# A change to a kernel

A Trainium2 kernel in raw Bass. Each change is traced through the code before it is run; then its result is given, and at the end why.

## The inputs

From the reference program:

~~~python
kernel_name = 'mk_seq_postln_d4_jaxref_r8_6eb67b'
~~~

The reference program's inputs, by name, type and shape:

~~~text
L0_attn_x: float32 [16, 256, 128]
L0_attn_Wq: float32 [128, 128]
L0_attn_bq: float32 [128]
L0_attn_Wk: float32 [128, 128]
L0_attn_bk: float32 [128]
L0_attn_Wv: float32 [128, 128]
L0_attn_bv: float32 [128]
L0_attn_Wo: float32 [128, 128]
L0_attn_bo: float32 [128]
L0_ffn_router_w: float32 [128, 8]
L0_ffn_w1: float32 [8, 128, 512]
L0_ffn_b1: float32 [8, 512]
L0_ffn_w2: float32 [8, 512, 128]
L0_ffn_b2: float32 [8, 128]
L1_attn_W: float32 [384, 128]
L1_attn_b: float32 [384]
L1_ffn_W_r: float32 [128, 128]
L1_ffn_W_k: float32 [128, 128]
L1_ffn_W_v: float32 [128, 128]
L1_ffn_mu_r: float32 [128]
L1_ffn_mu_k: float32 [128]
L2_attn_Wq: float32 [128, 128]
L2_attn_Wk: float32 [128, 128]
L2_attn_Wv: float32 [128, 128]
L2_attn_Wo: float32 [128, 128]
L2_ffn_W_r: float32 [128, 128]
L2_ffn_W_k: float32 [128, 128]
L2_ffn_W_v: float32 [128, 128]
L2_ffn_mu_r: float32 [128]
L2_ffn_mu_k: float32 [128]
L3_attn_W_q: float32 [128, 64]
L3_attn_W_k: float32 [128, 64]
L3_attn_W_v: float32 [128, 64]
L3_attn_W_o: float32 [64, 128]
L3_ffn_gate_w: float32 [16, 128]
L3_ffn_w1: float32 [16, 128, 512]
L3_ffn_w2: float32 [16, 512, 128]
~~~

## The kernel

This version passes the check below. Parts that the changes do not touch are left out, as marked.

~~~python
from contextlib import ExitStack
import numpy as np
import concourse.bass as bass
from concourse import mybir
P = 128
D = 128
SEQS = 16
S = 256
TILES = SEQS * S // P
HEADS = 16
DH = D // HEADS
SLOTS = 4
EPS = 1e-5
E0 = 8
F = 512
FC = F // P
CAP0 = SEQS * S
ROOM0 = CAP0 + S
GROUPS0 = 2 * SEQS + E0 - 1
E3 = 16
CAP3 = 320
# ... lines 22 to 33 left out
class Seq:
    def __init__(self, n, slot, least, turn):
        self.n, self.slot, self.least, self.turn = n, slot, least, turn
    def back(self, k):
        return self.n - (k if isinstance(self.n, int) else min(k, self.least))
def sweep(eng, lags, step, n=SEQS, lead=0):
    def peeled(s):
        step(lambda k: Seq(s - k, (s - k) % SLOTS, s - k, (s - k) // SLOTS) if 0 <= s - k < n else None)
    first = lags - 1 + lead
    full = n - first
    for s in range(first):
        peeled(s)
    with eng.Fori(0, full // SLOTS) as i:
        for c in range(SLOTS):
            s0 = first + c
            step(lambda k: Seq(SLOTS * i + (s0 - k), (s0 - k) % SLOTS, s0 - k,
                               i + (s0 - k) // SLOTS))
    for s in range(first + full // SLOTS * SLOTS, n + lags - 1):
        peeled(s)
def wait(eng, sem, n):
    if isinstance(n, int) and n <= 0:
        return
    eng.wait_ge(sem, n)
# ... lines 57 to 64 stand in the diff
        def sem(name):
            return ctx.enter_context(nc.semaphore(name))
        xg = sb("xg", [P, TILES, D])
        wm = sb("wm", [P, len(MATS), D])
        cv = sb("cv", [P, len(COLS)])
        row1 = sb("row1", [1, len(ROWS) * D])
        rowb = sb("rowb", [P, len(ROWS), D])
        ident = sb("ident", [P, P])
# ... lines 73 to 86 left out
        zero_col = sb("zero_col", [P, 1])
        EM = max(E0, E3)
        NG = GROUPS0 + 1
        LD = 64
        rw0 = sb("rw0", [P, E0])
        rw3 = sb("rw3", [P, E3])
# ... lines 93 to 95 left out
        iota_g = sb("iota_g", [P, NG])
        base0 = sb("base0", [P, 2, E0])
        base3 = sb("base3", [P, 2, E3])
# ... lines 99 to 101 left out
        zt = sb("zt", [P, CAP3])
# ... lines 103 to 119 left out
        scr = nc.dram_tensor("scr", (SLOTS, 2, 3, P, S), BF16).ap()
        def psum(name, shape, dt=F32):
            return ctx.enter_context(nc.psum_tensor(name, shape, dt))
        p0 = psum("p0", [P, 512])
# ... lines 124 to 127 left out
        passed = sem("passed")
# ... lines 129 to 182 left out
        def load_x(sp, q, done, normed):
            sp.wait_ge(ln_x, 2 * normed) if normed else sp.wait_ge(x_in, 16)
            wait_apart(sp, xt_ps, done + q.back(3), passed)
            sp.dma_start(xs[q.slot][:, :, :], xg[:, bass.ds(2 * q.n, 2), :]).then_inc(x_loaded[q.slot], 16)
        def transpose_x(pe, q, done):
            pe.wait_ge(x_loaded[q.slot], 16 * (done // SLOTS + q.turn + 1))
            pe.transpose(p0[:, 0:P], xs[q.slot][:, 0, :], ident[:, :])
            pe.transpose(p0[:, P:S], xs[q.slot][:, 1, :], ident[:, :]).then_inc(xt_ps, 1)
        def copy_xt(act, q, done):
            act.wait_ge(xt_ps, done + q.n + 1)
            nc.scalar.copy(xt[q.slot][:, 1:1 + S], p0[:, 0:S]).then_inc(xt_sb, 1)
        def norm_stats(dve, q, done):
# ... lines 195 to 197 left out
            for t in range(2):
                wait_apart(dve, ln_st, 2 * (done + q.n) + 1 + t, passed)
                nc.vector.bn_aggr(mv[q.slot][:, t, :], st[q.slot][:, t, :]).then_inc(ln_mv, 1)
        def norm_rstd(pool, q, done):
            wait_apart(pool, ln_mv, 2 * (done + q.n + 1), passed)
# ... lines 203 to 213 left out
        def heads_sync(sp, a, g, n):
            def step(at):
                if (q := at(0)):
                    load_x(sp, q, g, n)
                if (q := at(2)):
                    sp.wait_ge(mt_sb, a + q.n + 1)
                    for t in range(2):
                        sp.dma_start(qs[q.slot][48:51, :, t * P:t * P + P],
                                     mt[q.slot % 2][48 * t:48 * t + 48, :]).then_inc(mrows[q.slot], 16)
                if (q := at(0)):
                    sp.wait_ge(part3, a + q.n + 1)
                    for i in range(2):
                        sp.dma_start(scr[q.slot, i].rearrange("t p k -> p t k"),
                                     parts[q.slot % 2][:, :, i, :]).then_inc(to_scr, 16)
                    wait_apart(sp, to_scr, 32 * (a + q.n + 1), passed)
                    wait_apart(sp, ts_ps, 8 * (a + q.back(3)), passed)
                    for i, stack, lists in ((0, qs, ((0, 3), (0, 2), (0, 1))),
                                            (1, ks, ((0, 1), (0, 1), (0, 1), (1, 2), (1, 2), (2, 3)))):
                        at_row = 0
                        for lo, hi in lists:
                            src = scr[q.slot, i, lo:hi].rearrange("t (d h) k -> (t d) h k", h=HEADS)
                            sp.dma_start(stack[q.slot][at_row:at_row + 8 * (hi - lo), :, :],
                                         src).then_inc(stacked[q.slot], 16)
                            at_row += 8 * (hi - lo)
            sweep(sp, 5, step)
        def heads_tensor(pe, a, g, causal, layer):
            def scores_t(q, j):
                b, kt = j // 2, j % 2
                pe.wait_ge(stacked[q.slot], SPLITS * (a // SLOTS + q.turn + 1))
                pe.wait_ge(mrows[q.slot], 32 * (a // SLOTS + q.turn + 1))
                wait(pe, e_sb, 8 * (a + q.n) + j)
                for i in range(4):
                    h = 4 * b + i
                    dst = pt[:, i // 2, (i % 2) * S:(i % 2) * S + S]
# ... lines 248 to 258 left out
            def scores_m(q, j):
                b, qt = j // 2, j % 2
                if j == 0:
                    pe.wait_ge(stacked[q.slot], SPLITS * (a // SLOTS + q.turn + 1))
                wait(pe, ms_max, 8 * (a + q.n) + j)
                for i in range(4):
                    h = 4 * b + i
                    dst = pm[:, i // 2, (i % 2) * S:(i % 2) * S + S]
# ... lines 267 to 290 left out
            def step(at):
                for j in range(8):
# ... lines 293 to 298 left out
                    if j == 0:
                        if (q := at(0)):
                            wait(pe, v_sb, 2 * (a + q.n))
                            wait(pe, ont_sb, a + q.back(3))
                            transpose_x(pe, q, g)
                        if (q := at(2)):
                            wait(pe, res_sb, n_of(layer) + q.back(1))
                            if at(1):
                                pe.wait_ge(qk_sb, 2 * (a + at(1).n + 1))
                            wait_apart(pe, m_parts, 4 * (a + q.n + 1), passed)
# ... lines 309 to 311 left out
                    if j == 1 and (q := at(0)):
# ... lines 313 to 318 left out
                        wait(pe, res_sb, n_of(layer) + q.back(3))
# ... lines 320 to 353 left out
        def heads_scalar(act, a, g, causal):
# ... lines 355 to 361 left out
            def step(at):
                for j in range(8):
# ... lines 364 to 372 left out
                    if j == 0 and (q := at(2)):
                        act.wait_ge(mt_ps, a + q.n + 1)
                        wait(act, ts_ps, 8 * (a + q.back(1)))
                        nc.scalar.copy(mt[q.slot % 2][:, :], p1[0:96, :].bitcast(BF16)[:, 0:P]).then_inc(mt_sb, 1)
                    if j == 2 and (q := at(0)):
                        act.wait_ge(qk_sb, 2 * (a + q.n + 1))
                        wait(act, to_scr, 32 * (a + q.back(1)))
# ... lines 380 to 383 left out
                    if j == 6 and (q := at(3)):
                        act.wait_ge(ont_ps, a + q.n + 1)
                        wait(act, y_ps, a + q.back(1))
                        nc.scalar.copy(ont[q.slot % 2][:, :], p0[:, 0:S]).then_inc(ont_sb, 1)
            sweep(act, 5, step)
        def heads_vector(dve, a, n, causal, layer):
            def row_max(q, j):
                b, qt = j // 2, j % 2
                dve.wait_ge(ms_ps, 8 * (a + q.n) + j + 1)
                if j == 0:
                    wait(dve, m_parts, 4 * (a + q.back(1)))
# ... lines 395 to 398 left out
            def step(at):
                for j in range(8):
                    if (q := at(1)):
                        row_max(q, j)
                    if j == 0 and (q := at(4)):
                        dve.wait_ge(y_ps, a + q.n + 1)
                        wait(dve, ln_x, 2 * (n + q.back(3)))
# ... lines 406 to 410 left out
                        else:
                            nc.vector.tensor_tensor(res[q.slot][:, :, :], y,
                                                    xg[:, bass.ds(2 * q.n, 2), :], ALU.add).then_inc(res_sb, 1)
                        norm_stats(dve, q, n)
                    if j == 1 and (q := at(0)):
                        dve.wait_ge(qk_ps, a + q.n + 1)
                        wait(dve, part3, a + q.back(1))
# ... lines 418 to 428 left out
                        for t in range(2):
                            v = p0[:, t * P:t * P + P].rearrange("p (h d) -> p h d", h=HEADS)
                            dst = va[q.slot][:, t, :, 0:DH]
# ... lines 432 to 434 left out
                            else:
                                nc.vector.tensor_copy(dst, v).then_inc(v_sb, 1)
# ... lines 437 to 457 left out
                if (q := at(1)):
# ... lines 459 to 461 left out
                    wait(dve, mt_ps, a + q.back(1))
# ... lines 463 to 473 left out
        def heads_pool(pool, a, n, layer):
            def step(at):
                if (q := at(4)):
                    norm_rstd(pool, q, n)
                if (q := at(0)):
                    s = q.slot % 2
                    pool.wait_ge(part1, a + q.n + 1)
                    nc.gpsimd.tensor_tensor(rem[s][:, :, :], qk[s][:, :, :], parts[s][:, 0, :, :],
                                            ALU.subtract).then_inc(rest1, 1)
                    pool.wait_ge(part2, a + q.n + 1)
                    nc.gpsimd.tensor_tensor(parts[s][:, 2, :, :], rem[s][:, :, :], parts[s][:, 1, :, :],
                                            ALU.subtract).then_inc(part3, 1)
                if layer == 0 and (q := at(3)):
                    pool.wait_ge(x_in, 16)
                    pool.wait_ge(rows_sb, len(ROWS))
                    wait(pool, res_sb, q.back(3))
                    for t in range(2):
                        ins = nc.gpsimd.tensor_tensor(xb[q.slot][:, t:t + 1, :], xg[:, bass.ds(2 * q.n + t, 1), :],
                                                      row("bo0").unsqueeze(1), ALU.add)
                    ins.then_inc(xb_sb, 1)
            sweep(pool, 5, step)
        pt0, pt1, pm0, pm1, po0, po1 = (b[:, i, :] for b in (pt, pm, po) for i in range(2))
# ... lines 496 to 541 left out
        def single_scalar(act, g):
            def step(at):
                if (q := at(0)):
                    copy_xt(act, q, g)
                if (q := at(1)):
                    s = q.slot % 2
                    act.wait_ge(s1_nb, q.n + 1)
                    wait(act, y1_ps, q.back(1))
                    for t in range(2):
                        nc.scalar.activation(e1[s][:, t, :], pt1[:, t * S:t * S + S], ACT.Exp,
                                             bias=nb1[s][:, t:t + 1], scale=1.0 / D,
                                             accum_out=sum1[s][:, t:t + 1]).then_inc(e1_sb, 1)
            sweep(act, 4, step)
        def single_vector(dve, n):
            def step(at):
# ... lines 557 to 566 left out
                if (q := at(0)):
# ... lines 568 to 572 left out
                    wait(dve, vn_sb, 2 * (q.back(1)))
# ... lines 574 to 589 left out
        def add_x(dve, q, bank):
            nc.vector.tensor_tensor(res[q.slot][:, :, :], bank[:, 0:S].rearrange("p (t d) -> p t d", t=2),
                                    xg[:, bass.ds(2 * q.n, 2), :], ALU.add).then_inc(res_sb, 1)
# ... lines 593 to 602 left out
            def step(at):
                if (q := at(1)):
                    s = q.slot % 2
                    pe.wait_ge(mix_sb, 2 * (a + q.n + 1))
                    wait(pe, r_sb, a + q.n)
                    for t in range(2):
                        last = pe.matmul(p1[:, t * P:t * P + P], mix[s][:, 0, t * P:t * P + P], mat(f"r{layer}"),
                                         start=True, stop=True)
                    last.then_inc(r_ps, 1)
                    wait(pe, kr_sb, a + q.n)
                    pe.matmul(pt0[:, 0:S], mat(f"m{layer}"), mix[s][:, 1, :], start=True, stop=True).then_inc(k_ps, 1)
                if (q := at(0)):
                    wait(pe, xt_sb, g + q.n)
                    transpose_x(pe, q, g)
                if (q := at(2)):
                    pe.wait_ge(ka_sb, a + q.n + 1)
                    wait(pe, gv_sb, a + q.n)
                    for t in range(2):
                        last = pe.matmul(pt1[:, t * P:t * P + P], ka[q.slot % 2][:, t * P:t * P + P],
                                         mat(f"w{layer}"), start=True, stop=True)
                    last.then_inc(vf_ps, 1)
            sweep(pe, 4, step)
        def mixing_scalar(act, a, g):
            def step(at):
                if (q := at(0)):
                    copy_xt(act, q, g)
                if (q := at(1)):
                    act.wait_ge(r_ps, a + q.n + 1)
                    nc.scalar.activation(rs[q.slot][:, :, :], p1[:, 0:S].rearrange("p (t d) -> p t d", t=2),
                                         ACT.Sigmoid).then_inc(r_sb, 1)
                    act.wait_ge(k_ps, a + q.n + 1)
                    wait(act, ka_sb, a + q.back(1))
                    nc.scalar.activation(kr[q.slot % 2][:, :], pt0[:, 0:S], ACT.Relu).then_inc(kr_sb, 1)
            sweep(act, 4, step)
        def mixing_vector(dve, a, g, n, layer):
            def step(at):
                if (q := at(3)):
                    norm_apply(dve, q, n)
                if (q := at(0)):
                    s = q.slot % 2
                    dve.wait_ge(xt_sb, g + q.n + 1)
                    wait(dve, k_ps, a + q.back(1))
# ... lines 645 to 663 left out
        def mixing_pool(pool, a, n):
            def step(at):
                if (q := at(1)):
                    s = q.slot % 2
                    pool.wait_ge(kr_sb, a + q.n + 1)
                    wait(pool, vf_ps, a + q.back(1))
                    nc.gpsimd.tensor_tensor(ka[s][:, :], kr[s][:, :], kr[s][:, :], ALU.mult).then_inc(ka_sb, 1)
                if (q := at(2)):
                    norm_rstd(pool, q, n)
            sweep(pool, 4, step)
        def norm_pool(pool, n, lags, lag):
            def step(at):
                if (q := at(lag)):
                    norm_rstd(pool, q, n)
# ... lines 678 to 698 left out
        def linear_tensor(pe, g, n):
            def step(at):
                if (q := at(2)):
# ... lines 702 to 707 left out
                    pe.matmul(po0[:, LD:2 * LD], am[s][:, 2, :], k1, start=False, stop=True).then_inc(o3_ps, 1)
# ... lines 709 to 725 left out
                if (q := at(2)):
# ... lines 727 to 729 left out
                    pe.transpose(po1[:, 0:P], o3[q.slot % 2][:, :, :].rearrange("p t d -> p (t d)"),
                                 ident[:, :]).then_inc(ot3_ps, 1)
                if (q := at(0)):
# ... lines 733 to 736 left out
                    pe.matmul(p0[0:LD, S:2 * S], wl[:, 2, :], xq, start=True, stop=True).then_inc(t3_ps, 1)
# ... lines 738 to 751 left out
        def linear_scalar(act, g):
            def step(at):
                if (q := at(0)):
                    copy_xt(act, q, g)
                if (q := at(2)):
                    act.wait_ge(ot3_ps, q.n + 1)
                    wait(act, y3_ps, q.back(1))
                    nc.scalar.copy(ot3[q.slot % 2][:, :], po1[:, 0:P]).then_inc(ot3_sb, 1)
                if (q := at(0)):
                    s = q.slot % 2
                    act.wait_ge(t3_ps, q.n + 1)
                    wait(act, a3_ps, q.back(1))
                    nc.scalar.copy(vt3[s][:, :], p0[0:LD, S:2 * S]).then_inc(vt3_sb, 1)
                    act.wait_ge(low_sb, 2 * q.n + 1)
                    wait(act, tok_sb, q.back(1))
                    nc.scalar.activation(elt[s][:, :], lowt[s][:, :], ACT.Exp).then_inc(el_sb, 1)
                    act.wait_ge(low_sb, 2 * q.n + 2)
                    nc.scalar.activation(el[s][:, :], low[s][:, :], ACT.Exp).then_inc(el_sb, 1)
            sweep(act, 4, step)
        def linear_vector(dve, n):
            def step(at):
# ... lines 773 to 796 left out
                if (q := at(0)):
                    s = q.slot % 2
                    dve.wait_ge(t3_ps, q.n + 1)
                    wait(dve, el_sb, 2 * (q.back(1)))
# ... lines 801 to 818 left out
        def load_x_routed(sp, g, n, before, each):
            def step(at):
                if (q := at(0)):
                    wait_apart(sp, scattered[q.slot], before // SLOTS + each * q.turn, passed)
                    load_x(sp, q, g, n)
            sweep(sp, 3, step)
        def load_x_only(sp, lags, g, n):
            def step(at):
                if (q := at(0)):
                    load_x(sp, q, g, n)
# ... lines 829 to 844 left out
        xs0 = nc.dram_tensor("sorted0", (E0 * ROOM0 + 8 * S, D), F32).ap()
        ys0 = nc.dram_tensor("result0", (NG * S, D), F32).ap()
        xs3 = nc.dram_tensor("sorted3", (E3 * CAP3 + SEQS * S, D), F32).ap()
        ys3 = nc.dram_tensor("result3", (E3 * CAP3, D), F32).ap()
# ... lines 849 to 853 left out
        gap_sb, eg_sb, wt_sb, place_sb, zeroed = (sem(s) for s in (
# ... lines 855 to 857 left out
            def step(at):
                if (q := at(0)):
                    wait(pe, xt_sb, g + q.n)
                    transpose_x(pe, q, g)
                if (q := at(1)):
                    pe.wait_ge(sel_sb, a + q.n + 1)
                    pe.wait_ge(seen_sb, a // SEQS + a + q.n + 1)
                    wait(pe, rank_sb, a + q.n)
                    s = sel[q.slot]
                    pe.matmul(pt0[:, 0:E], upto16[:, :], s[:, 0, 0:E], start=True, stop=False)
                    pe.matmul(pt0[:, 0:E], ones16[:, :], seen[q.slot][:, 0:E], start=False, stop=True)
                    pe.matmul(pt0[:, E:2 * E], upto16[:, :], s[:, 1, 0:E], start=True, stop=False)
                    pe.matmul(pt0[:, E:2 * E], ones16[:, :], s[:, 0, 0:E], start=False, stop=False)
                    pe.matmul(pt0[:, E:2 * E], ones16[:, :], seen[q.slot][:, 0:E], start=False,
                              stop=True).then_inc(rank_ps, 1)
                if (q := at(0)):
                    pe.wait_ge(xt_sb, g + q.n + 1)
                    wait(pe, lg_sb, a + q.n)
                    for t in range(2):
                        last = pe.matmul(p1[:, t * E:t * E + E], xt[q.slot][:, 1 + t * P:1 + t * P + P], rw[:, :],
                                         start=True, stop=True)
                    last.then_inc(lg_ps, 1)
            sweep(pe, 3, step)
        def route_scalar(act, a, g, E):
            def step(at):
                if (q := at(0)):
                    copy_xt(act, q, g)
                if (q := at(1)):
                    s = q.slot % 2
                    act.wait_ge(gap_sb, 2 * (a + q.n + 1))
                    nc.scalar.activation(eg[s][:, :, 0:E], gap[s][:, :, 0:E], ACT.Exp).then_inc(eg_sb, 1)
            sweep(act, 3, step)
        def route_vector(dve, a, E, choices, base):
            nc.vector.memset(seen[0][:, :], 0.0).then_inc(seen_sb, 1)
            def step(at):
                if (q := at(0)):
# ... lines 894 to 897 left out
                    wait_apart(dve, lg_sb, k + 1, passed)
                    for t in range(2):
                        nc.vector.max(top[s][:, t, :], lg[s][:, t, 0:E]).then_inc(top_sb, 1)
                    for t in range(2):
                        wait_apart(dve, top_sb, 2 * k + 1 + t, passed)
# ... lines 903 to 921 left out
                if (q := at(1)):
# ... lines 923 to 934 left out
                    if choices == 2:
# ... lines 936 to 944 left out
                        wait(dve, scattered[q.slot], 64 * q.turn)
# ... lines 946 to 960 left out
                        nc.vector.tensor_tensor(weight[:, bass.ds(2 * q.n, 2), 1:2], e2.unsqueeze(2),
                                                weight[:, bass.ds(2 * q.n, 2), 0:1], ALU.mult).then_inc(wt_sb, 1)
                    else:
# ... lines 964 to 974 left out
                        nc.vector.tensor_scalar(keep, pl[s][:, 0, :], float(CAP3), None, ALU.is_le).then_inc(wt_sb, 1)
# ... lines 976 to 985 left out
                        dve.wait_ge(scattered[q.slot], 64 * (SEQS // SLOTS) + 32 * q.turn)
# ... lines 987 to 999 left out
        def route_pool(pool, a, choices, rows):
            def step(at):
                if (q := at(2)):
                    wait_apart(pool, place_sb, a + q.n + 1, passed)
                    for i in range(choices):
                        for t in range(2):
                            pool.indirect_dma_start(
                                out=rows, out_offset=bass.IndirectOffsetOnAxis(ap=place[q.slot][:, i, t:t + 1], axis=0),
                                in_=xs[q.slot][:, t, :], in_offset=None).then_inc(scattered[q.slot], 16)
# ... lines 1009 to 1013 left out
        grp = sb("grp", [P, E0])
        cum = sb("cum", [P, E0])
        past = sb("past", [P, NG, E0])
        spent = sb("spent", [P, NG, E0])
        g_e = sb("g_e", [P, NG])
        g_b = sb("g_b", [P, NG])
        g_j = sb("g_j", [P, NG])
        g_o = sb("g_o", [P, NG])
        g_exp = sb("g_exp", [P, NG], I32)
        g_off = sb("g_off", [P, NG], I32)
        delta = sb("delta", [P, E0])
        ends = sb("ends", [P, E0])
        place_f = sb("place_f", [P, 2 * TILES])
        shift = sb("shift", [P, 2 * TILES, E0])
# ... lines 1028 to 1031 left out
        def list_tensor(pe):
            pe.wait_ge(seen_sb, SEQS + 1)
            pe.wait_ge(lg_sb, SEQS)
            pe.matmul(p1[:, 0:E0], ones16[:, :], seen[0][:, 0:E0], start=True, stop=True).then_inc(count_ps, 1)
        def list_vector(dve):
# ... lines 1037 to 1043 left out
            chain(v.tensor_copy(count_i[:, :], p1[:, 0:E0]))
            chain(v.tensor_scalar(count_f[:, :], p1[:, 0:E0], float(S - 1), None, ALU.add))
# ... lines 1046 to 1048 left out
            chain(v.tensor_tensor_scan(cum[:, :], ones[:, 0:E0], grp[:, :], 0.0, ALU.mult, ALU.add))
            chain(v.tensor_tensor(past[:, :, :], cum[:, :].unsqueeze(1).to_broadcast([P, NG, E0]),
                                  iota_g[:, :].unsqueeze(2).to_broadcast([P, NG, E0]), ALU.is_le))
            chain(v.tensor_reduce(g_e[:, :], past[:, :, :], AX.X, ALU.add))
            chain(v.tensor_tensor(spent[:, :, :], past[:, :, :], grp[:, :].unsqueeze(1).to_broadcast([P, NG, E0]),
# ... lines 1054 to 1059 left out
            chain(v.tensor_scalar(g_j[:, :], g_e[:, :], float(E0 - 1), None, ALU.min))
# ... lines 1061 to 1063 left out
            chain(v.tensor_scalar(ends[:, :], iota_e[:, 0:E0], float(ROOM0), float(ROOM0), ALU.mult, ALU.add))
            flat = places[:, :, :].rearrange("p t c -> p (t c)")
            wide = [P, 2 * TILES, E0]
# ... lines 1067 to 1070 left out
            chain(v.tensor_reduce(moved[:, :], shift[:, :, :], AX.X, ALU.add))
            chain(v.tensor_tensor(flat, place_f[:, :], moved[:, :], ALU.add))
        def list_sync(sp):
            sp.wait_ge(list_sb, LIST)
            for s in scattered:
                sp.wait_ge(s, 64 * SEQS // SLOTS)
            for e in range(E0):
# ... lines 1078 to 1172 stand in the diff
            hb = [pt0, pt1, pm0, pm1]
            def step(at):
                if (q := at(1)):
                    wait(act, yt_ps, a + q.back(1))
# ... lines 1177 to 1186 stand in the diff
                    wait(dve, he_ps, 4 * (a + q.back(1)))
                    nc.vector.tensor_copy(xet[q.slot % 2][:, 0:T], p0[:, 0:T]).then_inc(xet_sb, 1)
                if (q := at(2)):
# ... lines 1190 to 1212 stand in the diff
        part = [sb(f"part{i}", [P, 2, D]) for i in range(2)]
        row_at, wrow_sb, part_sb = (sem(s) for s in ("row_at", "wrow_sb", "part_sb"))
        gathered = [sem(f"gathered{i}") for i in range(SLOTS)]
        def gather_pool(pool, a, n, choices, rows, outs_done, got):
            for s in grp_out:
                pool.wait_ge(s, outs_done // SLOTS)
            def step(at):
                if (q := at(3)):
                    norm_rstd(pool, q, n)
                if (q := at(1)):
                    pool.wait_ge(row_at, a + q.n + 1)
                    wait_apart(pool, res_sb, n + q.back(3), passed)
                    for t in range(2):
                        for i in range(choices):
                            pool.indirect_dma_start(
                                out=yr[q.slot][:, t, i, :], out_offset=None, in_=rows,
                                in_offset=bass.IndirectOffsetOnAxis(ap=at_row[q.slot][:, t, i:i + 1], axis=0)
                            ).then_inc(gathered[q.slot], 16)
            sweep(pool, 5, step)
        def gather_vector(dve, a, n, choices, got):
            def step(at):
                if (q := at(4)):
                    norm_apply(dve, q, n)
                if (q := at(0)):
                    wait(dve, gathered[q.slot], got // SLOTS + 32 * choices * q.turn)
                    nc.vector.tensor_copy(at_row[q.slot][:, :, 0:choices],
                                          places[:, bass.ds(2 * q.n, 2), 0:choices]).then_inc(row_at, 1)
                    nc.vector.tensor_copy(wrow[q.slot][:, :, 0:choices],
                                          weight[:, bass.ds(2 * q.n, 2), 0:choices]).then_inc(wrow_sb, 1)
                if (q := at(2)):
                    dve.wait_ge(wrow_sb, a + q.n + 1)
                    dve.wait_ge(gathered[q.slot], got // SLOTS + 32 * choices * (q.turn + 1))
                    src = xg[:, bass.ds(2 * q.n, 2), :]
                    if choices == 2:
                        for t in range(2):
                            nc.vector.scalar_tensor_tensor(part[q.slot % 2][:, t:t + 1, :], yr[q.slot][:, t, 0:1, :],
                                                           wrow[q.slot][:, t, 0:1], src[:, t:t + 1, :],
                                                           ALU.mult, ALU.add).then_inc(part_sb, 1)
                        dve.wait_ge(part_sb, 2 * (q.n + 1))
                        src = part[q.slot % 2][:, :, :]
                    for t in range(2):
                        last = nc.vector.scalar_tensor_tensor(res[q.slot][:, t:t + 1, :],
                                                              yr[q.slot][:, t, choices - 1:choices, :],
                                                              wrow[q.slot][:, t, choices - 1:choices],
                                                              src[:, t:t + 1, :], ALU.mult, ALU.add)
                    last.then_inc(res_sb, 1)
                    norm_stats(dve, q, n)
            sweep(dve, 5, step)
        def store_out(sp, n):
            def step(at):
                if (q := at(4)):
                    sp.wait_ge(ln_x, 2 * (n + q.n + 1))
                    sp.dma_start(out[bass.ds(2 * q.n, 2)].rearrange("t p d -> p t d"),
                                 xg[:, bass.ds(2 * q.n, 2), :]).then_inc(out_done, 16)
            sweep(sp, 5, step)
            sp.wait_ge(out_done, 16 * SEQS)
        N = SEQS
# ... lines 1270 to 1272 left out
        def _(sp):
            sp.dma_start(xg[:, :, :], x.rearrange("t p d -> p t d")).then_inc(x_in, 16)
            sp.dma_start(wm[:, :, :], mats.rearrange("p (m d) -> p m d", d=D)).then_inc(w_in, 16)
            sp.dma_start(cv[:, :], cols).then_inc(w_in, 16)
            sp.dma_start(row1[:, :], rows).then_inc(w_in, 16)
            sp.dma_start(rw0[:, :], router0).then_inc(w_in, 16)
            sp.dma_start(rw3[:, :], gate).then_inc(w_in, 16)
            sp.dma_start(wl[:, :, :], w_l3.rearrange("p (m d) -> p m d", d=LD)).then_inc(w_in, 16)
            for t in range(2):
                sp.dma_start(wo[t * LD:t * LD + LD, :], wo_l3).then_inc(w_in, 16)
            sp.wait_ge(consts, CONSTS)
            sp.dma_start(xs3[0:E3 * CAP3, :].rearrange("n d -> (n d)").rearrange("(e p k) -> p e k", p=P, e=E3),
                         zt[:, :].unsqueeze(1).to_broadcast([P, E3, CAP3])).then_inc(zeroed, 16)
            sp.dma_start(xs0[E0 * ROOM0:E0 * ROOM0 + 8 * S, :].rearrange("(e p r) d -> p e (r d)", p=P, e=8),
                         zt[:, 0:2 * D].unsqueeze(1).to_broadcast([P, 8, 2 * D])).then_inc(zeroed, 16)
            heads_sync(sp, 0, 0, 0)
            load_x_routed(sp, N, N, 0, 64)
            list_sync(sp)
            experts_sync(sp, 0, True)
            load_x_only(sp, 4, 2 * N, 2 * N)
            load_x_only(sp, 4, 3 * N, 3 * N)
            heads_sync(sp, N, 4 * N, 4 * N)
            load_x_only(sp, 4, 5 * N, 5 * N)
            load_x_only(sp, 4, 6 * N, 6 * N)
            load_x_routed(sp, 7 * N, 7 * N, 64 * N, 32)
            experts_sync(sp, NG, False)
            store_out(sp, 7 * N)
        @block.tensor
        def _(pe):
            pe.wait_ge(w_in, W_IN)
            pe.wait_ge(consts, CONSTS)
            pe.wait_ge(consts_v, CONSTS_V)
            pe.matmul(po0[:, 0:3 * D], ones[0:1, :], row1[:, :], start=True, stop=True).then_inc(rows_ps, 1)
            pe.wait_ge(rows_sb, len(ROWS))
# ... lines 1307 to 1320 stand in the diff
            route_scalar(act, 0, N, E0)
            experts_scalar(act, 0, S, NG, True)
            single_scalar(act, 2 * N)
            mixing_scalar(act, 0, 3 * N)
            heads_scalar(act, N, 4 * N, True)
            mixing_scalar(act, N, 5 * N)
            linear_scalar(act, 6 * N)
            route_scalar(act, N, 7 * N, E3)
            experts_scalar(act, NG, CAP3, E3, False)
        @block.vector
        def _(dve):
# ... lines 1332 to 1338 left out
            dve.wait_ge(rows_ps, 1)
            for i in range(len(ROWS)):
                nc.vector.tensor_copy(rowb[:, i, :], po0[:, i * D:i * D + D]).then_inc(rows_sb, 1)
            dve.wait_ge(rows_sb, len(ROWS))
            dve.wait_ge(consts_v, CONSTS_V)
            dve.wait_ge(x_in, 16)
# ... lines 1345 to 1351 stand in the diff
            heads_vector(dve, N, 4 * N, True, 2)
            mixing_vector(dve, N, 5 * N, 5 * N, 2)
# ... lines 1354 to 1360 stand in the diff
            g = nc.gpsimd
            for t, v in ((ident, 0.0), (ones, 1.0), (upto, 1.0), (hide_k, 0.0), (hide_q, 0.0), (half, -0.5),
                         (zt, 0.0), (zero_col, 0.0), (ones16, 1.0), (upto16, 1.0), (ident16, 0.0)):
                g.memset(t[tuple([slice(None)] * len(t.shape))], v).then_inc(cleared, 1)
            for i in range(SLOTS):
                g.memset(ks[i][:, :, :], 1.0).then_inc(cleared, 1)
            pool.wait_ge(cleared, 11 + SLOTS)
            for t in (ident, ident16):
# ... lines 1369 to 1379 left out
            g.iota(iota_g[:, :], [[1, NG]], base=0, channel_multiplier=0, **ig).then_inc(consts, 1)
            g.iota(dump[:, :], [[P, TILES]], base=DUMP, channel_multiplier=1, **ig).then_inc(consts, 1)
            g.iota(base0[:, :, :], [[0, 2], [ROOM0, E0]], base=-1, channel_multiplier=0, **ig).then_inc(consts, 1)
            g.iota(base3[:, :, :], [[0, 2], [CAP3, E3]], base=-1, channel_multiplier=0, **ig).then_inc(consts, 1)
            heads_pool(pool, 0, 0, 0)
            route_pool(pool, 0, 2, xs0)
            gather_pool(pool, 0, N, 2, ys0, 16 * NG, 0)
            norm_pool(pool, 2 * N, 4, 2)
            mixing_pool(pool, 0, 3 * N)
            heads_pool(pool, N, 4 * N, 2)
# ... lines 1390 to 1398 stand in the diff
    from concourse import mybir as _mybir
    from concourse.bass_utils import run_bass_kernel_spmd as _run
    a = {k: _np.asarray(v) for k, v in inputs.items()}
    def turned(w):
        return w.T
    def by_dim(w):
# ... lines 1405 to 1410 stand in the diff
            turned(w1[0:D]), turned(w1[D:2 * D]), turned(w1[2 * D:3 * D]),
            turned(a["L1_ffn_W_r"]), turned(a["L1_ffn_W_k"]), turned(a["L1_ffn_W_v"]),
            by_dim(a["L2_attn_Wq"]), by_dim(a["L2_attn_Wk"]), turned(a["L2_attn_Wv"]), turned(a["L2_attn_Wo"]),
            turned(a["L2_ffn_W_r"]), turned(a["L2_ffn_W_k"]), turned(a["L2_ffn_W_v"])]
    cols = [col_by_dim(a["L0_attn_bq"]), col_by_dim(a["L0_attn_bk"]), b1[0:D], b1[D:2 * D],
            a["L1_ffn_mu_r"], a["L1_ffn_mu_k"], a["L2_ffn_mu_r"], a["L2_ffn_mu_k"]]
    laid = {
        "x": a["L0_attn_x"].reshape(TILES, P, D),
        "mats": _np.concatenate(mats, axis=1),
# ... lines 1420 to 1434 stand in the diff
    for name in _INS:
        v = _np.ascontiguousarray(laid[name])
        arrays[f"in_{name}"] = v
        args.append(nc.dram_tensor(f"in_{name}", v.shape, _mybir.dt.from_np(v.dtype), kind="ExternalInput").ap())
    args.append(nc.dram_tensor("out_x", (TILES, P, D), F32, kind="ExternalOutput").ap())
    post_norm_stack(nc, *args)
    r = _run(nc, [arrays], core_ids=[0])
    return r.results[0]["out_x"].reshape(SEQS, S, D)
~~~

## The check

Each version is built for the chip and then run in the instruction-level simulator with its race detector on. The run must end, and the outputs must be finite and agree with the reference within bounds. A version can fail by a data race, a semaphore race, a deadlock, NaN or inf, wrong values, a read of memory that it has not written, or a refusal by the build. The simulator fills memory that was never written with NaN and refuses most reads of bytes that still belong to an earlier tile. The race detector takes semaphore waits and drains, with what follows from them, as order. Queue order serves between TensorE's matmuls and transposes, except in the row-tile case below; on another engine it does not order a compute instruction's write after an earlier compute instruction's read, whatever the distance. It also counts as data races, when nothing orders them, two engines on one PSUM bank and 32-partition quadrant, reads included; two matmuls from different row tiles of one tiling mode into one bank and quadrant; and two Pool instructions in which different Q7 cores both read or both write the same 16 partitions, the cores being counted from each operand's start partition. A wait on an engine's compute instruction covers its earlier compute instructions. Most reads of SBUF or PSUM bytes last written under another tensor's name are refused, padding included.

## Change 1, to the kernel above

~~~diff
--- before.py
+++ after.py
@@ -57,8 +57,8 @@
 def wait_apart(eng, sem, n, passed):
     wait(eng, sem, n)
     eng.sem_inc(passed, 1)
-def post_norm_stack(nc, x, mats, cols, rows, router0, w1_0, b1_0, w2_0, b2_0,
-                    w_l3, wo_l3, gate, w1_3, w2_3, out):
+def post_norm_stack(nc, x, mats, cols, rows, router0, pack0,
+                    w_l3, wo_l3, gate, pack3, out):
     with ExitStack() as ctx:
         def sb(name, shape, dt=F32, at=ctx):
             return at.enter_context(nc.sbuf_tensor(name, shape, dt))
@@ -1078,95 +1078,77 @@
                 c = sp.value_load(count_i[0:1, e:e + 1], min_val=0, max_val=CAP0)
                 sp.dma_start(xs0[bass.ds(c + e * ROOM0, S), :].rearrange("(p r) d -> p (r d)", p=P),
                              zt[:, 0:2 * D]).then_inc(tails, 16)
-        we1 = [sb(f"we1_{i}", [P, F]) for i in range(SLOTS)]
-        we2 = [sb(f"we2_{i}", [P, FC, D]) for i in range(SLOTS)]
-        be1 = [sb(f"be1_{i}", [P, FC]) for i in range(SLOTS)]
-        be2 = [sb(f"be2_{i}", [P, 1]) for i in range(SLOTS)]
-        xe = [sb(f"xe{i}", [P, 3, D]) for i in range(SLOTS)]
+        W2_AT, B1_AT, B2_AT = F, F + FC * D, F + FC * D + FC
+        we = [sb(f"we{i}", [P, B2_AT + 1]) for i in range(SLOTS)]
+        xe = [sb(f"xe{i}", [P, 4, D]) for i in range(SLOTS)]
         xet = [sb(f"xet{i}", [P, CAP3]) for i in range(2)]
         he = [sb(f"he{i}", [P, FC, CAP3]) for i in range(2)]
         yt = [sb(f"yt{i}", [P, CAP3]) for i in range(2)]
-        ye = [sb(f"ye{i}", [P, 3, D]) for i in range(SLOTS)]
+        ye = [sb(f"ye{i}", [P, 4, D]) for i in range(SLOTS)]
         xet_ps, xet_sb, he_ps, he_sb, yt_ps, yt_sb, ye_ps, ye_sb = (sem(s) for s in (
             "xet_ps", "xet_sb", "he_ps", "he_sb", "yt_ps", "yt_sb", "ye_ps", "ye_sb"))
         grp_in = [sem(f"grp_in{i}") for i in range(SLOTS)]
         grp_out = [sem(f"grp_out{i}") for i in range(SLOTS)]
+        IN = 16 * 2
         def pieces(T):
-            return [(i, min(P, T - i * P)) for i in range(-(-T // P))]
-        IN0 = 16 * 5
-        IN3 = 16 * 4
+            k = next(k for k in range(1, T) if T % k == 0 and T // k <= P)
+            return k, T // k
         def experts_sync(sp, a, first):
             if first:
                 sp.wait_ge(tails, 16 * E0)
-                sp.wait_ge(zeroed, 32)
             else:
                 for s in scattered:
                     sp.wait_ge(s, (64 + 32) * SEQS // SLOTS)
-                sp.wait_ge(zeroed, 32)
-            offs = {}
-            def step(at):
-                if (q := at(0)):
-                    wait_apart(sp, yt_ps, a + q.back(3), passed)
+            sp.wait_ge(zeroed, 32)
+            T = S if first else CAP3
+            k, m = pieces(T)
+            rows_in, rows_out = (xs0, ys0) if first else (xs3, ys3)
+            packed, width = (pack0, B2_AT + 1) if first else (pack3, B1_AT)
+            def step(at):
+                if (q := at(0)):
+                    wait_apart(sp, yt_sb, a + q.back(3), passed)
                     if first:
                         e = sp.value_load(g_exp[0:1, bass.ds(q.n, 1)], min_val=0, max_val=E0 - 1)
                         r = sp.value_load(g_off[0:1, bass.ds(q.n, 1)], min_val=0, max_val=E0 * ROOM0 + 7 * S)
-                        sp.dma_start(xe[q.slot][:, 0:2, :], xs0[bass.ds(r, S), :].rearrange("(t p) d -> p t d", p=P)
-                                     ).then_inc(grp_in[q.slot], 16)
-                        sp.dma_start(we1[q.slot][:, :], w1_0[bass.ds(e, 1)].rearrange("e d f -> d (e f)")
-                                     ).then_inc(grp_in[q.slot], 16)
-                        sp.dma_start(we2[q.slot][:, :, :], w2_0[bass.ds(e, 1)].rearrange("e (c f) d -> f (e c) d", c=FC)
-                                     ).then_inc(grp_in[q.slot], 16)
-                        sp.dma_start(be1[q.slot][:, :], b1_0[bass.ds(e, 1)].rearrange("e f c -> f (e c)")
-                                     ).then_inc(grp_in[q.slot], 16)
-                        sp.dma_start(be2[q.slot][:, :], b2_0[bass.ds(e, 1)].rearrange("e d o -> d (e o)")
-                                     ).then_inc(grp_in[q.slot], 16)
                     else:
-                        src = xs3[bass.ds(q.n * CAP3, CAP3), :]
-                        sp.dma_start(xe[q.slot][:, 0:2, :], src[0:2 * P, :].rearrange("(t p) d -> p t d", p=P)
-                                     ).then_inc(grp_in[q.slot], 16)
-                        sp.dma_start(xe[q.slot][0:CAP3 - 2 * P, 2, :], src[2 * P:CAP3, :]).then_inc(grp_in[q.slot], 16)
-                        sp.dma_start(we1[q.slot][:, :], w1_3[bass.ds(q.n, 1)].rearrange("e d f -> d (e f)")
-                                     ).then_inc(grp_in[q.slot], 16)
-                        sp.dma_start(we2[q.slot][:, :, :], w2_3[bass.ds(q.n, 1)].rearrange("e (c f) d -> f (e c) d", c=FC)
-                                     ).then_inc(grp_in[q.slot], 16)
-                if (q := at(3)):
+                        e, r = q.n, q.n * CAP3
+                    sp.dma_start(xe[q.slot][0:m, 0:k, :], rows_in[bass.ds(r, T), :].rearrange("(p t) d -> p t d", t=k)
+                                 ).then_inc(grp_in[q.slot], 16)
+                    sp.dma_start(we[q.slot][:, 0:width], packed[bass.ds(e, 1)].rearrange("e p w -> p (e w)")
+                                 ).then_inc(grp_in[q.slot], 16)
+                if (q := at(5)):
                     wait_apart(sp, ye_sb, a + q.n + 1, passed)
-                    if first:
-                        sp.dma_start(ys0[bass.ds(q.n * S, S), :].rearrange("(t p) d -> p t d", p=P), ye[q.slot][:, 0:2, :]
-                                     ).then_inc(grp_out[q.slot], 16)
-                    else:
-                        dst = ys3[bass.ds(q.n * CAP3, CAP3), :]
-                        sp.dma_start(dst[0:2 * P, :].rearrange("(t p) d -> p t d", p=P), ye[q.slot][:, 0:2, :]
-                                     ).then_inc(grp_out[q.slot], 16)
-                        sp.dma_start(dst[2 * P:CAP3, :], ye[q.slot][0:CAP3 - 2 * P, 2, :]).then_inc(grp_out[q.slot], 16)
-            sweep(sp, 4, step, NG if first else E3)
-        def experts_tensor(pe, a, T, n, loads, loaded):
+                    sp.dma_start(rows_out[bass.ds(q.n * T, T), :].rearrange("(p t) d -> p t d", t=k),
+                                 ye[q.slot][0:m, 0:k, :]).then_inc(grp_out[q.slot], 16)
+            sweep(sp, 6, step, NG if first else E3)
+        def experts_tensor(pe, a, T, n):
             hb = [pt0, pt1, pm0, pm1]
+            k, m = pieces(T)
             def step(at):
                 if (q := at(0)):
                     wait(pe, xet_sb, a + q.n)
-                    pe.wait_ge(grp_in[q.slot], loaded // SLOTS + loads * (q.turn + 1))
-                    for i, m in pieces(T):
-                        last = pe.transpose(p0[:, i * P:i * P + m], xe[q.slot][0:m, i, :], ident[0:m, 0:m])
+                    pe.wait_ge(grp_in[q.slot], IN * (a // SLOTS + q.turn + 1))
+                    for i in range(k):
+                        last = pe.transpose(p0[:, i * m:i * m + m], xe[q.slot][0:m, i, :], ident[0:m, 0:m])
                     last.then_inc(xet_ps, 1)
                 if (q := at(1)):
                     pe.wait_ge(xet_sb, a + q.n + 1)
                     for c in range(FC):
                         wait(pe, he_sb, 4 * (a + q.back(1)) + c + 1)
-                        pe.matmul(hb[c][:, 0:T], we1[q.slot][:, c * P:c * P + P], xet[q.slot % 2][:, 0:T],
+                        pe.matmul(hb[c][:, 0:T], we[q.slot][:, c * P:c * P + P], xet[q.slot % 2][:, 0:T],
                                   start=True, stop=True).then_inc(he_ps, 1)
                 if (q := at(2)):
                     wait(pe, yt_sb, a + q.n)
                     pe.wait_ge(he_sb, 4 * (a + q.n + 1))
                     for c in range(FC):
-                        last = pe.matmul(po0[:, 0:T], we2[q.slot][:, c, :], he[q.slot % 2][:, c, 0:T],
-                                         start=(c == 0), stop=(c == FC - 1))
+                        last = pe.matmul(po0[:, 0:T], we[q.slot][:, W2_AT + c * D:W2_AT + c * D + D],
+                                         he[q.slot % 2][:, c, 0:T], start=(c == 0), stop=(c == FC - 1))
                     last.then_inc(yt_ps, 1)
                 if (q := at(3)):
                     pe.wait_ge(yt_sb, a + q.n + 1)
                     wait(pe, ye_sb, a + q.n)
-                    for i, m in pieces(T):
-                        last = pe.transpose(po1[0:m, i * P:i * P + P], yt[q.slot % 2][:, i * P:i * P + m], ident[:, :])
+                    for i in range(k):
+                        last = pe.transpose(po1[0:m, i * D:i * D + D], yt[q.slot % 2][:, i * m:i * m + m], ident[:, :])
                     last.then_inc(ye_ps, 1)
             sweep(pe, 4, step, n)
         def experts_scalar(act, a, T, n, biased):
@@ -1177,10 +1159,11 @@
                     for c in range(FC):
                         act.wait_ge(he_ps, 4 * (a + q.n) + c + 1)
                         nc.scalar.activation(he[q.slot % 2][:, c, 0:T], hb[c][:, 0:T], ACT.Gelu_apprx_tanh,
-                                             bias=be1[q.slot][:, c:c + 1] if biased else zero_col[:, :]
+                                             bias=we[q.slot][:, B1_AT + c:B1_AT + c + 1] if biased else zero_col[:, :]
                                              ).then_inc(he_sb, 1)
             sweep(act, 4, step, n)
-        def experts_vector(dve, a, T, n, biased, outs, out0):
+        def experts_vector(dve, a, T, n, biased):
+            k, m = pieces(T)
             def step(at):
                 if (q := at(0)):
                     dve.wait_ge(xet_ps, a + q.n + 1)
@@ -1190,23 +1173,16 @@
                     dve.wait_ge(yt_ps, a + q.n + 1)
                     wait(dve, ye_ps, a + q.back(1))
                     if biased:
-                        nc.vector.tensor_scalar(yt[q.slot % 2][:, 0:T], po0[:, 0:T], be2[q.slot][:, :], None,
-                                                ALU.add).then_inc(yt_sb, 1)
+                        nc.vector.tensor_scalar(yt[q.slot % 2][:, 0:T], po0[:, 0:T], we[q.slot][:, B2_AT:B2_AT + 1],
+                                                None, ALU.add).then_inc(yt_sb, 1)
                     else:
                         nc.vector.tensor_copy(yt[q.slot % 2][:, 0:T], po0[:, 0:T]).then_inc(yt_sb, 1)
                 if (q := at(3)):
                     dve.wait_ge(ye_ps, a + q.n + 1)
-                    wait(dve, grp_out[q.slot], out0 // SLOTS + outs * q.turn)
-                    whole = T // P
-                    nc.vector.tensor_copy(ye[q.slot][:, 0:whole, :],
-                                          po1[:, 0:whole * P].rearrange("p (t d) -> p t d", t=whole)
-                                          ).then_inc(ye_most if T % P else ye_sb, 1)
-                    if T % P:
-                        dve.wait_ge(ye_most, q.n + 1)
-                        nc.vector.tensor_copy(ye[q.slot][0:T % P, whole, :],
-                                              po1[0:T % P, whole * P:whole * P + P]).then_inc(ye_sb, 1)
+                    wait(dve, grp_out[q.slot], 16 * (a // SLOTS + q.turn))
+                    nc.vector.tensor_copy(ye[q.slot][0:m, 0:k, :],
+                                          po1[0:m, 0:k * D].rearrange("p (t d) -> p t d", t=k)).then_inc(ye_sb, 1)
             sweep(dve, 4, step, n)
-        ye_most = sem("ye_most")
         at_row = [sb(f"at_row{i}", [P, 2, 2], U32) for i in range(SLOTS)]
         wrow = [sb(f"wrow{i}", [P, 2, 2]) for i in range(SLOTS)]
         yr = [sb(f"yr{i}", [P, 2, 2, D]) for i in range(SLOTS)]
@@ -1307,14 +1283,14 @@
             heads_tensor(pe, 0, 0, False, 0)
             route_tensor(pe, 0, N, E0, rw0)
             list_tensor(pe)
-            experts_tensor(pe, 0, S, NG, IN0, 0)
+            experts_tensor(pe, 0, S, NG)
             single_tensor(pe, 2 * N, 2 * N)
             mixing_tensor(pe, 0, 3 * N, 1)
             heads_tensor(pe, N, 4 * N, True, 2)
             mixing_tensor(pe, N, 5 * N, 2)
             linear_tensor(pe, 6 * N, 6 * N)
             route_tensor(pe, N, 7 * N, E3, rw3)
-            experts_tensor(pe, NG, CAP3, E3, IN3, IN0 * NG)
+            experts_tensor(pe, NG, CAP3, E3)
         @block.scalar
         def _(act):
             heads_scalar(act, 0, 0, False)
@@ -1345,7 +1321,7 @@
             heads_vector(dve, 0, 0, False, 0)
             route_vector(dve, 0, E0, 2, base0)
             list_vector(dve)
-            experts_vector(dve, 0, S, NG, True, 16, 0)
+            experts_vector(dve, 0, S, NG, True)
             gather_vector(dve, 0, N, 2, 0)
             single_vector(dve, 2 * N)
             mixing_vector(dve, 0, 3 * N, 3 * N, 1)
@@ -1354,7 +1330,7 @@
             linear_vector(dve, 6 * N)
             dve.wait_ge(wt_sb, 5 * N)
             route_vector(dve, N, E3, 1, base3)
-            experts_vector(dve, NG, CAP3, E3, False, 32, 16 * NG)
+            experts_vector(dve, NG, CAP3, E3, False)
             gather_vector(dve, N, 7 * N, 1, 64 * N)
         @block.gpsimd
         def _(pool):
@@ -1390,9 +1366,8 @@
             mixing_pool(pool, N, 5 * N)
             norm_pool(pool, 6 * N, 4, 2)
             route_pool(pool, N, 1, xs3)
-            gather_pool(pool, N, 7 * N, 1, ys3, 16 * NG + 32 * E3, 64 * N)
-_INS = ["x", "mats", "cols", "rows", "router0", "w1_0", "b1_0", "w2_0", "b2_0", "w_l3", "wo_l3", "gate",
-        "w1_3", "w2_3"]
+            gather_pool(pool, N, 7 * N, 1, ys3, 16 * (NG + E3), 64 * N)
+_INS = ["x", "mats", "cols", "rows", "router0", "pack0", "w_l3", "wo_l3", "gate", "pack3"]
 def kernel(**inputs):
     import numpy as _np
     import concourse.bacc as _bacc
@@ -1405,6 +1380,8 @@
         return w.reshape(HEADS, DH, D).transpose(1, 0, 2).reshape(D, D).T
     def col_by_dim(b):
         return b.reshape(HEADS, DH).T.reshape(D)
+    def by_chunk(w):
+        return w.reshape(-1, FC, P, D).transpose(0, 2, 1, 3).reshape(-1, P, FC * D)
     w1 = a["L1_attn_W"]
     b1 = a["L1_attn_b"]
     mats = [by_dim(a["L0_attn_Wq"]), by_dim(a["L0_attn_Wk"]), turned(a["L0_attn_Wv"]), turned(a["L0_attn_Wo"]),
@@ -1420,15 +1397,13 @@
         "cols": _np.stack(cols, axis=1),
         "rows": _np.concatenate([a["L0_attn_bv"], a["L0_attn_bo"], b1[2 * D:3 * D]]).reshape(1, 3 * D),
         "router0": a["L0_ffn_router_w"],
-        "w1_0": a["L0_ffn_w1"],
-        "b1_0": a["L0_ffn_b1"].reshape(E0, FC, P).transpose(0, 2, 1),
-        "w2_0": a["L0_ffn_w2"],
-        "b2_0": a["L0_ffn_b2"].reshape(E0, D, 1),
+        "pack0": _np.concatenate([a["L0_ffn_w1"], by_chunk(a["L0_ffn_w2"]),
+                                  a["L0_ffn_b1"].reshape(E0, FC, P).transpose(0, 2, 1),
+                                  a["L0_ffn_b2"].reshape(E0, D, 1)], axis=2),
         "w_l3": _np.concatenate([a["L3_attn_W_q"], a["L3_attn_W_k"], a["L3_attn_W_v"]], axis=1),
         "wo_l3": a["L3_attn_W_o"],
         "gate": a["L3_ffn_gate_w"].T,
-        "w1_3": a["L3_ffn_w1"],
-        "w2_3": a["L3_ffn_w2"],
+        "pack3": _np.concatenate([a["L3_ffn_w1"], by_chunk(a["L3_ffn_w2"])], axis=2),
     }
     nc = _bacc.Bacc("TRN2", target_bir_lowering=False, num_devices=1)
     arrays, args = {}, []
~~~

### Trace

1. Hunks in order.
 - The signature takes `pack0` and `pack3` in place of six weight and bias tensors.
 - The buffers `we1`, `we2`, `be1`, `be2` become one `we` of 1029 columns. `xe` and `ye` grow from 3 to 4 blocks.
 - `pieces` returns an even split. `experts_sync` is merged: two loads per group, the wait moved from `yt_ps` to `yt_sb`, the store moved from lag 3 to lag 5.
 - `experts_tensor`, `experts_scalar` and `experts_vector` use `we`, and `experts_tensor` and `experts_vector` also `k, m`. `ye_most` goes.
 - Call sites, `outs_done`, `_INS` and the host packing follow.

2. Shapes. `pieces(256)`: k=1 gives 256 > 128, k=2 gives 128, so (2, 128). `pieces(320)`: k=1 and 2 give 320 and 160, k=3 does not divide, k=4 gives 80, so (4, 80). `xe[q.slot][0:m, 0:k, :]` fits `[P, 4, D]` in both phases. The transposes fill `p0` columns 0:320, which is 1280 bytes of one bank, and the DVE copy `p0[:, 0:T]` reads exactly those.

3. Does the row order survive? The load maps row p*k+t to partition p, block t. The transpose of block i puts it in column i*m+p. The last transpose takes `yt[..., i*m:i*m+m]`, so column i*m+p returns to `po1` partition p, block i. The store uses the same "(p t) d". For T=320, row 7 is p=1, t=3, column 241, then ye[1,3], then row 7. The gather indices stay right.

4. PE operands. `xe[q.slot][0:80, i, :]` against `ident[0:80, 0:80]` has contraction 80 starting at partition 0; all four pieces share one row position, so no two row tiles meet in `p0`'s bank. The other transpose writes `po1[0:80, i*D:i*D+D]`, up to column 512, exactly 2 KiB. The allocation of `po` is left out; `po0, po1` come from the same `b[:, i, :]` slicing as `pt`, whose printed uses span 512 columns. DVE reads `po1[0:80, 0:512]`, all written by the four transposes. PSUM to SBUF in fp32 by VectorE is legal.

5. Packing. `a["L0_ffn_w1"]` supplies 512 columns, `by_chunk` reshapes (E, 4, 128, D) to (E, 128, 4*D), so column W2_AT+c*D+d holds w2[c*128+f, d], as the old "e (c f) d -> f (e c) d" did. Biases take 4 and 1 columns: 1024..1027 and 1028. Width is 1029 for `pack0` and 1024 for `pack3`, matching `packed, width`. `_INS` order equals the parameter order. Phase two never touches bias columns, because `biased` is False there.

6. Are `xe` and `we` overwritten too early? Load n replaces group n-4. `wait_apart(sp, yt_sb, a + q.back(3), passed)` for n=4 asks 1, meaning group 0's `yt_sb`. That increment sits on the DVE instruction reading the `B2_AT` column. DVE had waited `yt_ps`, PE had waited `he_sb` 4*(a+q.n+1), which covers ACT's bias reads, and PE's `yt_ps` covers its earlier transposes and matmuls. Middle trip n=20: asks 17, so group 16 is finished. Phase two n=0: asks 40-3=37, group 36, same slot 0. With the store now late, the former `yt_ps` would have left the bias read open; the new semaphore shuts it.

7. Sweep with 6 lags. NG = 32+8-1+1 = 40: first=5, full=35, eight loop trips cover steps 5 to 36, peeled steps 37 to 44 follow, and step 44 stores group 39. E3=16: first=5, full=11, two trips to step 12, peeled 13 to 20; step 20 stores group 15. In the loop, `at(5)` is 4*i+c, slot c; `at(0)` has least 5 or more, so `back(3)` is a full 3.

8. Semaphore counts. `grp_in[slot]` gains 32 per group; PE asks `IN * (a // SLOTS + q.turn + 1)`: 32 for the first group, 320 for phase one's last, 32*11=352 for phase two's first, and 448 last. Two DMAs share a semaphore, but only the full 32 is awaited, and the slot's next pair is issued only after that group's `yt_sb`. `grp_out[slot]` gains 16 per group: DVE asks 16*turn, then 16*(10+turn). The first gather asks 640//4=160, ten stores; the second 16*56//4=224, fourteen stores. Both agree.

9. Can the late store deadlock? DVE at its step s copies `ye` for group s-3, waiting for the store of s-7. Sync issues that at its step s-2, after load s-2, which needs `yt_sb` of group s-6, given at DVE step s-4. Load s needs group s-4's `yt`, DVE step s-2, and the previous store asks for `ye_sb` of s-6, DVE step s-3. PE's `grp_in` wait at step s depends only on its own steps up to s-2. Every dependency points backwards, at s=7 as at s=39, and drain steps issue no loads.

10. `ye` reuse: group n writes slot n%4 after `grp_out` shows store n-4 landed, and the store waits `ye_sb` a+q.n+1. The single copy now carries that increment, so removing `ye_most` leaves no wait behind.

11. DRAM order. `tails`, `scattered` and `zeroed` waits remain ahead of the loads; `zeroed` at 32 is merely common to both branches. The ranges `bass.ds(r, 256)` and `bass.ds(q.n * 320, 320)` equal the old ones, so no unwritten rows enter. `value_load` runs in more peeled steps (12 copies against 8), each with short-lived registers.

12. Space. Weights keep 4116 bytes per slot; `xe` and `ye` add 512 bytes each, times four slots, 4096 bytes per partition in all. Several allocations are left out, so the total cannot be formed. The growth is small.

13. Operand rules: `we[..., B2_AT:B2_AT+1]` is a [P, 1] fp32 pointer scalar at a 4-byte-aligned offset, and the tensor input is in PSUM, so VectorE has only one tensor input. The ACT bias is likewise a [P, 1] column.

14. Weighing. No fault was met. The riskiest new access is the load over `we[q.slot]` while DVE could still read its bias column; `wait_apart(sp, yt_sb, a + q.back(3), passed)` closes it. What remains open is unseen space and the width of `po`. The forecast is that the version passes.

Verdict before the run: it passes the check (chance of passing: 85 in 100).

### Result

The version passed the check.

## Why change 1 passed

A near version failed with a data race:

~~~text
RaceCondition: Single-core race (core 0)
WRITE(we0) without proper synchronization with prior op READ(we0) which is DVE instruction #892, but this WRITE is only synchronized with DVE instructions through #890. The current op is SDMA packets on HWDGE queue of SP (qSPDynamicHW) engines 0,1,2,3,4,5,6,7,8,9,10,11,12,13,14,15 (#268 on engine 0).
[cut]
~~~

From that version to this one:

~~~diff
--- before.py
+++ after.py
@@ -1107,5 +1107,5 @@
             def step(at):
                 if (q := at(0)):
-                    wait_apart(sp, yt_ps, a + q.back(3), passed)
+                    wait_apart(sp, yt_sb, a + q.back(3), passed)
                     if first:
                         e = sp.value_load(g_exp[0:1, bass.ds(q.n, 1)], min_val=0, max_val=E0 - 1)
~~~

The riskiest place is the load `we[q.slot][:, 0:width]`, which replaces the weights that group n-4 used. In phase one the last reader of that slot is the DVE `tensor_scalar` that takes `we[q.slot][:, B2_AT:B2_AT + 1]`, and it is the instruction that increments `yt_sb`. `wait_apart(sp, yt_sb, a + q.back(3), passed)` asks n-3 counts, so group n-4's add has finished. PE's `he_sb` wait before its `yt_ps` increment covers ACT's bias reads, and the `yt_ps` wait before the add covers PE's reads.

The near version differs only in waiting on `yt_ps`, which shows that PE has finished and leaves the DVE add open. Its message names exactly that: an SP-queue WRITE of `we0` against a DVE READ of `we0`, ordered only through an earlier DVE instruction.

The kernel before the change also waited on `yt_ps`. It was protected because the store at lag 3, one step earlier, made Sync wait for `ye_sb` of group n-4. At lag 5 that earlier store covers only group n-6.

The rule comes from the message and the check: a write needs a semaphore path to an earlier read by another engine. The SBUF page of the Trainium skill places the two accesses on separate ports, which gives no order.

On a chip. No chip run of this version is shown, and a pass in the simulator leaves that open.

The trace in hindsight. Step 6 decided it: it matched `yt_sb` to the DVE read of the `B2_AT` column and said "the former `yt_ps` would have left the bias read open", which the near version's run shows. Recounting gives the same 12 against 8 `value_load` copies, 160 and 224 for `grp_out`, 352 and 448 for `grp_in`, and 4096 bytes of growth. Step 4 took the width of `po1` from `pt` because its allocation is left out; the pass settles that, and the space total left open in step 12, for the build and the simulator.

To carry over. When a store is moved to a later lag, check which slot reuses its wait had been ordering, and make the reload wait on the semaphore of the slot's last reader rather than on the producer before it.
